# A change to a kernel

A Trainium2 kernel in raw Bass. Each change is traced through the code before it is run; then its result is given, and at the end why.

## The inputs

From the reference program:

~~~python
kernel_name = 'mk_conv_attn_hybrid_d2_conv_nchw1024_r4_29b6e8'
~~~

The reference program's inputs, by name, type and shape:

~~~text
x: float32 [16, 256, 14, 14]
L0_conv_w1: float32 [64, 256, 1, 1]
L0_conv_b1: float32 [64]
L0_conv_g1: float32 [64]
L0_conv_be1: float32 [64]
L0_conv_w2: float32 [64, 64, 3, 3]
L0_conv_b2: float32 [64]
L0_conv_g2: float32 [64]
L0_conv_be2: float32 [64]
L0_conv_w3: float32 [256, 64, 1, 1]
L0_conv_b3: float32 [256]
L0_conv_g3: float32 [256]
L0_conv_be3: float32 [256]
L0_conv_residual_scale: float32 [1]
L1_attn_w_qkv: float32 [256, 768]
L1_attn_w_out: float32 [256, 256]
L1_attn_b_out: float32 [256]
L1_ffn_gate_w: float32 [256, 8]
L1_ffn_gate_b: float32 [8]
L1_ffn_w1: float32 [8, 256, 1024]
L1_ffn_b1: float32 [8, 1024]
L1_ffn_w2: float32 [8, 1024, 256]
L1_ffn_b2: float32 [8, 256]
~~~

## The kernel

This version passes the check below. Parts that the changes do not touch are left out, as marked.

~~~python
from contextlib import ExitStack
import concourse.bass as bass
from concourse import mybir
F32 = mybir.dt.float32
I32 = mybir.dt.int32
FR = mybir.dt.float32r
U32 = mybir.dt.uint32
ALU = mybir.AluOpType
ACT = mybir.ActivationFunctionType
X = mybir.AxisListType.X
B, C, HW, SIDE = 16, 256, 196, 14
TOKENS = B * HW
MID = 64
HALF = HW // 2
TILES = B * 2
CHUNKS = 8
CW = 2 * HW
HEADS, DH = 16, 16
E, FF = 8, 1024
BN_EPS = LN_EPS = 1e-5
COLS = -(-TOKENS // 128) + 1
NONE = E * COLS
ROW = C + E + 1
SLOTS = (2 * TOKENS - E) // 128 + E
W1HI, W1LO, W2HI, W2LO = 0, 2 * FF, 4 * FF, 6 * FF
WSET = 8 * FF
BSET = FF + C
UNITS = 2 * E
UW = 2 * FF
EARLY = 2
LAG = {"in": 0, "norm": 1, "qkv": 2, "soft": 3, "ctx": 4, "out": 5, "norm2": 6}
STEPS = {
    "in": {"vec": ["mix0", "mix1"], "act": ["relu0", "relu1", "keep"], "pe": ["turn"]},
    "norm": {"vec": ["stat0", "stat1", "agg0", "agg1"], "act": ["norm0", "norm1", "xT"], "pe": ["xT"], "pool": ["bias"]},
    "qkv": {"pe": ["v", "q", "k"]},
    "soft": {"vec": ["kneg", "qmax", "qsub", "qsum", "qrec", "krec"],
             "act": ["v", "kexp0", "kexp1", "qexp", "kT"], "pe": ["kT"], "pool": ["q"]},
    "ctx": {"vec": ["ctx0", "ctx1"], "act": ["proj"], "pe": ["ctx", "proj"]},
    "out": {"vec": ["add"], "pe": ["out"]},
    "norm2": {"vec": ["stat0", "stat1", "agg0", "agg1"], "act": ["norm0", "norm1", "xT"], "pe": ["xT", "logits"]},
    "root": {"vec": ["eps", "seed", "guess"] + [f"newton{k}{m}" for k in range(3) for m in range(3)] + ["shift"]},
    "route": {"vec": ["bias", "max", "sub", "sum", "top0", "top1", "top2", "top3", "at0", "at1", "at2", "at3",
# ... lines 43 to 46 left out
ROUTE_LAG = 8
SLOTS_A = B + 9
RING = 8
XR, YS = 8, 4
SOON = 4
def after(stage, engine, name, i):
    steps = STEPS[stage][engine]
    return i * len(steps) + steps.index(name) + 1
def moe_block(nc, x, w1t, w2t, w3t, norms, res_scale, wqkv, wout, bout, gate_w, gate_b, ew1, ew2, eb, out):
    split_w = nc.dram_tensor("split_weights", [E, 128, 2, 2 * UW], F32, kind="Internal").ap()
    norm_rows = nc.dram_tensor("rows_by_expert", [128 * (NONE + 1), ROW], F32, kind="Internal").ap()
    ctx = ExitStack()
    with ctx:
        def sb(name, shape, dt=F32):
            return ctx.enter_context(nc.sbuf_tensor(name, shape, dt))
        def sem(name):
            return ctx.enter_context(nc.semaphore(name))
        img = sb("img", [128, B, 4 * HW])
# ... lines 65 to 120 left out
        with ExitStack() as scope:
            def mem(name, shape, dt=F32):
                return scope.enter_context(nc.sbuf_tensor(name, shape, dt))
# ... lines 124 to 133 left out
        with ExitStack() as scope:
            def mem(name, shape):
                return scope.enter_context(nc.sbuf_tensor(name, shape, F32))
# ... lines 137 to 155 left out
        ps = ctx.enter_context(nc.psum_tensor("ps", [128, 8, 512], F32))
# ... lines 157 to 174 left out
        S = {st: {en: sem(f"{st}_steps_of_{en}") for en in STEPS[st]} for st in STEPS}
# ... lines 176 to 204 left out
        s_go = sem("adding_may_start")
        ps_chunk = lambda c, n=128: ps[0:n, c, 0:CW]
        block = ctx.enter_context(nc.Block())
        def wait_for(eng, stage, engine, name, i):
            if i >= 0:
                eng.wait_ge(S[stage][engine], after(stage, engine, name, i))
        @block.sync
        def _(sp):
# ... lines 213 to 223 left out
            def rest_made(u):
                if u < EARLY:
                    sp.wait_ge(s_lo, u + 1)
                else:
                    sp.wait_ge(s_lo_vec, u - EARLY + 1)
            def load_matrix(u):
                if u >= 2:
                    rest_made(u - 2)
                src = ew1[u // 2] if u % 2 == 0 else ew2[u // 2]
                sp.dma_start(raw[u % 2].rearrange("p (k f) -> p k f", k=2 if u % 2 == 0 else 8),
                             src.rearrange("(k p) f -> p k f", p=128)).then_inc(s_raw[u % 2], 16)
            def store_parts(u):
                sp.wait_ge(s_hi, u + 1)
                rest_made(u)
                sp.dma_start(split_w[u // 2, :, u % 2, :],
                             wset[:, (u % 2) * 3 * UW + UW:(u % 2 + 1) * 3 * UW].bitcast(F32)).then_inc(s_split[u % 2], 16)
# ... lines 240 to 243 left out
            sp.dma_start(gw[:, :, :], gate_w.rearrange("(k p) n -> p k n", p=128)).then_inc(s_wa, 16)
            for j in range(2):
                sp.dma_start(bo2[:, j, :], bout.rearrange("(a n) -> a n", a=1).to_broadcast([HALF, C])).then_inc(s_wa, 16)
            for j in range(4):
                sp.dma_start(gb[:, j, :], gate_b.rearrange("(a n) -> a n", a=1).to_broadcast([HALF, E])).then_inc(s_wa, 16)
            def load_expert(e, end=None):
                p, w = e % 2, WSET // WPARTS
                if e:
                    sp.wait_ge(s_w, LOAD_E * e)
                for n in range(WPARTS):
                    if end is not None and n == 0:
                        sp.wait_ge(s_hb, end * 2)
                    if end is not None and n == WPARTS // 2:
                        sp.wait_ge(s_y1, end)
                    sp.dma_start(wset[:, p * WSET + n * w:p * WSET + (n + 1) * w].bitcast(F32),
                                 split_w[e].rearrange("p m n -> p (m n)")[:, n * w:(n + 1) * w]).then_inc(s_w, 16)
                sp.dma_start(bset[:, p * BSET:(p + 1) * BSET],
                             eb[e:e + 1, :].to_broadcast([128, BSET])).then_inc(s_w, 16)
            sp.wait_ge(s_const, NCONST)
            sp.dma_start(norm_rows[128 * NONE:128 * (NONE + 1), :], padrow[:, :]).then_inc(s_ends, 16)
            sp.dma_start(out[TOKENS:TOKENS + 128, :], padrow[:, 0:C]).then_inc(s_padw, 16)
            def split_step(u):
                store_parts(u)
                if u + 2 < UNITS:
                    load_matrix(u + 2)
            for u in range(EARLY):
                split_step(u)
            for n in range(SLOTS_A):
                if n + EARLY < UNITS:
                    split_step(n + EARLY)
                i = n - LAG["out"]
                if 0 <= i < B:
                    wait_for(sp, "out", "vec", "add", i)
                    sp.dma_start(out[i * HW:(i + 1) * HW, :].rearrange("(j p) d -> p j d", p=HALF),
                                 img[0:HALF, i, 0:2 * C].rearrange("p (j d) -> p j d", j=2)).then_inc(s_res, 16)
                if n == UNITS - EARLY:
                    for a in range(2):
                        sp.wait_ge(s_split[a], 16 * UNITS // 2)
                    load_expert(0)
                if n == UNITS - EARLY + 2:
                    load_expert(1)
            sp.wait_ge(s_ends, 16)
            sp.wait_ge(s_tab, 1)
            for e in range(E):
                at = sp.value_load(pad_at[0:1, e:e + 1], min_val=0, max_val=128 * (NONE - 1))
                sp.dma_start(norm_rows[bass.ds(at, 128), :], padrow[:, :]).then_inc(s_ends, 16)
            sp.wait_ge(s_tab, TAB_STEPS)
            ends = [sp.value_load(last_tile[0:1, e - 2:e - 1], min_val=1, max_val=SLOTS) for e in range(2, E)]
            for e in range(2, E):
                load_expert(e, ends[e - 2])
        @block.gpsimd
        def _(pool):
            count = [0]
            def built(ins):
                ins.then_inc(s_const, 1)
                count[0] += 1
                pool.wait_ge(s_const, count[0])
            built(pool.memset(pad[:, :].bitcast(F32), 0.0))
            for t, v in ((ident, 0.0), (ones, 1.0), (upper, 1.0), (heads, 1.0), (padrow, 0.0)):
                built(pool.memset(t[:, :], v))
            built(pool.memset(run[:, :, :], 0.0))
            built(pool.memset(lt[:, :, :], 1.0))
            built(pool.iota(tokid_i[:, :], pattern=[[HALF, TILES]], base=0, channel_multiplier=1))
            built(pool.iota(iot, pattern=[[1, 64]], base=0, channel_multiplier=0))
            built(pool.affine_select(out=ident[:, :], in_=ident[:, :], compare_op=ALU.not_equal, fill=1.0,
                                     base=0, pattern=[[-1, 128]], channel_multiplier=1))
            built(pool.affine_select(out=upper[:, :], in_=upper[:, :], compare_op=ALU.is_gt, fill=0.0,
                                     base=0, pattern=[[1, HALF]], channel_multiplier=-1))
            hv = heads[:, :].rearrange("p (h d) -> p h d", d=DH)
            built(pool.affine_select(out=hv, in_=hv, compare_op=ALU.is_ge, fill=0.0,
                                     base=0, pattern=[[-DH, 8], [0, DH]], channel_multiplier=1))
            built(pool.affine_select(out=hv, in_=hv, compare_op=ALU.is_ge, fill=0.0,
                                     base=DH - 1, pattern=[[DH, 8], [0, DH]], channel_multiplier=-1))
            built(pool.affine_select(out=lt[:, :, :], in_=lt[:, :, :], compare_op=ALU.is_ge, fill=0.0,
                                     base=0, pattern=[[1, E], [-1, E]], channel_multiplier=0))
            built(pool.iota(padrow[:, C + E:ROW].bitcast(I32), pattern=[[0, 1]], base=TOKENS, channel_multiplier=1))
            built(pool.tensor_copy(iotf[:, :], iot))
            for j in range(4):
                built(pool.tensor_copy(expert_id[:, j, :], iot[0:HALF, 0:E]))
            for j in range(4):
                built(pool.tensor_scalar(expert_row[:, j, :], expert_id[:, j, :], float(128 * COLS), None, ALU.mult))
            assert count[0] == NCONST
            def split_rest(u):
                a = u % 2
                pool.wait_ge(s_hi, u + 1)
                pool.tensor_tensor(part_lo[a], raw[a], part_hi[a].bitcast(F32), ALU.subtract).then_inc(s_lo, 1)
            pool.wait_ge(s_wh, 2)
            pool.tensor_tensor(w2c[:, :, 1, :], w2s[:, :, :], w2c[:, :, 0, :].bitcast(F32),
                               ALU.subtract).then_inc(s_wl, 1)
            pool.tensor_tensor(w3l[:, :], w3s[:, :], w3h[:, :].bitcast(F32), ALU.subtract).then_inc(s_wl, 1)
            pool.wait_ge(s_pl, CHUNKS)
            for u in range(EARLY):
                split_rest(u)
            def norm_bias(i):
                wait_for(pool, "norm", "act", "norm1", i)
                t = img[0:HALF, i, 0:2 * C]
                pool.tensor_tensor(t, t, bo2[:, :, :].rearrange("p j d -> p (j d)"), ALU.add).then_inc(S["norm"]["pool"], 1)
            def soft_q(i):
                p = i % 2
                wait_for(pool, "soft", "vec", "qrec", i)
                wait_for(pool, "ctx", "pe", "ctx", i - 2)
                pool.tensor_tensor(qn[:, p, :].rearrange("p (g d) -> p g d", d=DH),
                                   qe[:, p, :].rearrange("p (g d) -> p g d", d=DH),
                                   qr[:, p, 2, :].unsqueeze(2).to_broadcast([HALF, 2 * HEADS, DH]),
                                   ALU.mult).then_inc(S["soft"]["pool"], 1)
            def send_rows(g, j):
                at = 2 * g % RING + j
                if j == 0:
                    wait_for(pool, "route", "vec", "scale", g)
                    wait_for(pool, "norm2", "act", "norm1", 2 * g + 1)
                    pool.tensor_copy(rows[:, at:at + 2, :, C + E:ROW].bitcast(I32).rearrange("p i j r -> p (i j r)"),
                                     tokid_i[:, 4 * g:4 * g + 4]).then_inc(s_tok, 1)
                    pool.wait_ge(s_tok, g + 1)
                    wait_for(pool, "route", "vec", "slots", g)
                for h in range(2):
                    for k in range(2):
                        t = 2 * j + h
                        pool.indirect_dma_start(norm_rows, bass.IndirectOffsetOnAxis(slot[:, g % 2, k, t:t + 1], 0),
                                                rows[:, at, h, :], None).then_inc(s_rows[g % (RING // 2)], 16)
            pool.wait_ge(s_wa, 9 * 16)
            for n in range(SLOTS_A):
                if 0 <= n - LAG["norm"] < B:
                    norm_bias(n - LAG["norm"])
                if 0 <= n - LAG["soft"] < B:
                    soft_q(n - LAG["soft"])
                if n >= ROUTE_LAG + 2:
                    send_rows((n - ROUTE_LAG - 2) // 2, n % 2)
            send_rows(B // 2 - 1, 1)
            pool.wait_ge(s_res, 16 * B)
            pool.wait_ge(s_padw, 16)
            def add_rows(i, r):
                pool.wait_ge(s_y, i + 1)
                if not isinstance(i, int) or i >= 1:
                    pool.wait_ge(s_add, i * 16)
                pool.sem_inc(s_go, 1)
                pool.indirect_dma_start(out, bass.IndirectOffsetOnAxis(xr[:, r % XR, C + E:ROW].bitcast(U32), 0), ys[:, r % YS, :], None,
                                        compute_op=ALU.add).then_inc(s_add, 16)
            pool.sem_inc(s_go, YS)
            for i in range(SLOTS):
                add_rows(i, i)
            pool.wait_ge(s_add, 16 * SLOTS)
        @block.scalar
        def _(act):
            def split_leading(u):
                a = u % 2
                act.wait_ge(s_raw[a], 16 * (u // 2 + 1))
                if u >= 2:
                    act.wait_ge(s_split[a], 16 * (u // 2))
                act.copy(part_hi[a], raw[a]).then_inc(s_hi, 1)
            for m in range(2):
                act.dma_start(w1s[:, :, m * MID:(m + 1) * MID],
                              w1t.rearrange("(k p) m -> p k m", p=128)).then_inc(s_w1, 16)
            act.wait_ge(s_wc, 16 * NCW)
            act.copy(w2c[:, :, 0, :], w2s[:, :, :]).then_inc(s_wh, 1)
            act.copy(w3h[:, :], w3s[:, :]).then_inc(s_wh, 1)
            for u in range(2):
                split_leading(u)
            def apply(layer, c):
                if layer or c >= 2:
                    act.wait_ge(s_pl, CHUNKS * layer + c - 1)
                n = (128, MID)[layer]
                act.activation(relu[0:n, c % 2, :], ps_chunk(c, n), ACT.Relu, bias=coef[0:n, layer, 1, 0:1],
                               scale=coef[0:n, layer, 0, 0:1]).then_inc(s_ca, 1)
            act.wait_ge(s_fin, 1)
            for c in range(CHUNKS):
                apply(0, c)
            act.wait_ge(s_sp, 1)
            act.activation(rs[:, 2:3], rs[:, 1:2], ACT.Exp, scale=-1.0).then_inc(s_sp, 1)
            act.wait_ge(s_sp, 3)
            act.activation(rs[:, 4:5], rs[:, 3:4], ACT.Ln).then_inc(s_sp, 1)
            for c in range(CHUNKS):
                act.wait_ge(s_conv, CHUNKS + c + 1)
                if c >= 2:
                    act.wait_ge(s_cs, c - 1)
                act.copy(cr[0:MID, c % 2, :], ps[MID:128, c, 0:CW]).then_inc(s_cr, 1)
            act.wait_ge(s_fin, 2)
            for c in range(CHUNKS):
                apply(1, c)
            for c in range(CHUNKS):
                for h in range(2):
                    act.wait_ge(s_conv, 2 * CHUNKS + 2 * c + h + 1)
                    act.copy(img[:, 2 * c:2 * c + 2, (2 + h) * HW:(3 + h) * HW],
                             ps_chunk((2 * c + h) % 8).rearrange("p (b n) -> p b n", b=2)).then_inc(s_ca, 1)
            def in_relu(i):
                p = i % 2
                for k in range(2):
                    wait_for(act, "in", "vec", f"mix{k}", i)
                    act.activation(tc[:, p, k, :], tc[:, p, k, :], ACT.Relu,
                                   bias=coef[:, 2, 1, k:k + 1]).then_inc(S["in"]["act"], 1)
            def in_keep(i):
                wait_for(act, "norm", "vec", "stat1", i)
                act.copy(img[0:HALF, i, 0:2 * C], psT[0:HALF, :]).then_inc(S["in"]["act"], 1)
            def normalise(stage, which, i, n, out):
                act.wait_ge(S["root"]["vec"], n * len(STEPS["root"]["vec"]))
                for j in range(2):
                    act.activation(out[j], img[0:HALF, i, j * C:(j + 1) * C], ACT.Identity,
                                   scale=sm[:, n % 2, 1, which, j:j + 1],
                                   bias=sm[:, n % 2, 3, which, j:j + 1]).then_inc(S[stage]["act"], 1)
            def norm_norm(i, n):
                wait_for(act, "norm", "pe", "xT", i - 2)
                normalise("norm", 0, i, n, [xh[:, i % 2, j, :] for j in range(2)])
            def norm2_norm(i, n):
                if i >= RING:
                    g = (i - RING) // 2
                    act.wait_ge(s_rows[g % (RING // 2)], 128 * (g // (RING // 2) + 1))
                normalise("norm2", 1, i, n, [rows[:, i % RING, j, 0:C] for j in range(2)])
            def norm_xT(i):
                wait_for(act, "norm", "pe", "xT", i)
                wait_for(act, "qkv", "pe", "k", i - 2)
                act.copy(xT[:, i % 2, :, :].rearrange("p k n -> p (k n)"), psX[:, 0:CW]).then_inc(S["norm"]["act"], 1)
            def soft_v(i):
                wait_for(act, "qkv", "pe", "v", i)
                wait_for(act, "out", "pe", "out", i - 3)
                act.copy(vT[:, i % 3, :, :].rearrange("p k n -> p (k n)"), psV[:, 0:CW]).then_inc(S["soft"]["act"], 1)
            def soft_exps(i):
                p = i % 2
                wait_for(act, "soft", "vec", "kneg", i)
                wait_for(act, "soft", "pe", "kT", i - 2)
                for h in range(2):
                    act.activation(ek[:, p, h, :], psK[:, h * HW:(h + 1) * HW], ACT.Exp, bias=kx[:, p, 0, h:h + 1],
                                   accum_out=kx[:, p, 1, h:h + 1]).then_inc(S["soft"]["act"], 1)
                wait_for(act, "soft", "vec", "qsub", i)
                act.activation(qe[:, p, :], qe[:, p, :], ACT.Exp, scale=float(DH) ** -0.5).then_inc(S["soft"]["act"], 1)
            def soft_kT(i):
                p = i % 2
                wait_for(act, "soft", "pe", "kT", i)
                wait_for(act, "ctx", "pe", "ctx", i - 2)
                act.copy(ekt[:, p, :, :].rearrange("p j d -> p (j d)"), psE[0:HALF, :]).then_inc(S["soft"]["act"], 1)
            def ctx_proj(i):
                wait_for(act, "ctx", "pe", "proj", i)
                wait_for(act, "out", "pe", "out", i - 2)
                act.copy(pr[:, i % 2, :, :].rearrange("p k d -> p (k d)"), psE[:, :]).then_inc(S["ctx"]["act"], 1)
            def norm2_xT(i):
                wait_for(act, "norm2", "pe", "xT", i)
                wait_for(act, "norm2", "pe", "logits", i - 2)
                act.copy(xT2[:, i % 2, :, :].rearrange("p k n -> p (k n)"), psL[:, 0:CW]).then_inc(S["norm2"]["act"], 1)
            def route_exp(g):
                wait_for(act, "route", "vec", "sub", g)
                act.activation(rt[:, 0], rt[:, 0], ACT.Exp).then_inc(S["route"]["act"], 1)
            for n in range(SLOTS_A):
                for stage, do in (("soft", soft_v), ("soft", soft_exps), ("in", in_relu),
                                  ("soft", soft_kT), ("norm2", lambda i: norm2_norm(i, n)),
                                  ("norm", lambda i: norm_norm(i, n))):
                    if 0 <= n - LAG[stage] < B:
                        do(n - LAG[stage])
                if n >= ROUTE_LAG and n % 2 == 0 and (n - ROUTE_LAG) // 2 < B // 2:
                    route_exp((n - ROUTE_LAG) // 2)
                for stage, do in (("in", in_keep), ("ctx", ctx_proj)):
                    if 0 <= n - LAG[stage] < B:
                        do(n - LAG[stage])
                if n + EARLY < UNITS:
                    split_leading(n + EARLY)
                for stage, do in (("norm", norm_xT), ("norm2", norm2_xT)):
                    if 0 <= n - LAG[stage] < B:
                        do(n - LAG[stage])
            act.activation(rs[:, 2:3], rs[:, 1:2], ACT.Gelu)
            act.wait_ge(s_tab, TAB_ROWS)
            for a in range(RING // 2 - 1):
                act.wait_ge(s_rows[a], 128 * len(range(a, B // 2, RING // 2)))
            act.wait_ge(s_padw, 16)
            blocks = norm_rows.rearrange("(c p) r -> c p r", p=128)
            def load_rows(i, r):
                column = act.value_load(tbi[0:1, 1, bass.ds(i, 1)], min_val=0, max_val=NONE)
                if i < SOON:
                    last, ends = (act.value_load(latei[0:1, k, i:i + 1], min_val=m, max_val=16 * E + m)
                                  for k, m in enumerate((128, 16)))
                    act.wait_ge(s_rows[RING // 2 - 1], last)
                    act.wait_ge(s_ends, ends)
                if i == SOON:
                    act.wait_ge(s_rows[RING // 2 - 1], 256)
                    act.wait_ge(s_ends, 16 + 16 * E)
                if not isinstance(i, int) or i >= XR:
                    act.wait_ge(s_go, i - XR + 2 + YS)
                act.dma_start(xr[:, r % XR, :], blocks[bass.ds(column, 1), :, :].rearrange("c p r -> (c p) r")
                              ).then_inc(s_xr[r % XR], 16)
            def turned(i, p):
                act.wait_ge(s_eT, i + 1)
                act.copy(xrTh[:, p, :], ps[:, 0, 0:C]).then_inc(s_xhi, 1)
            def gelu(i, p):
                for h in range(2):
                    act.wait_ge(s_hb, 2 * i + h + 1)
                    act.activation(hb[:, p, h * 512:(h + 1) * 512], hb[:, p, h * 512:(h + 1) * 512],
                                   ACT.Gelu).then_inc(s_ge, 1)
            def turned_hidden(i, p):
                for h in range(2):
                    act.wait_ge(s_hT, 2 * i + h + 1)
                    act.copy(hTh[:, p, h * 512:(h + 1) * 512], ps[:, 3 + h, :]).then_inc(s_hhi, 1)
            def act_slot(m, r):
                st = isinstance(m, int)
                p = r % 2
                if not st or 0 <= m - 2 < SLOTS:
                    turned_hidden(m - 2, p)
                if not st or m < SLOTS:
                    turned(m, p)
                if not st or 0 <= m - 1 < SLOTS:
                    gelu(m - 1, 1 - p)
                if not st or m + 3 < SLOTS:
                    load_rows(m + 3, r + 3)
            for i in range(3):
                load_rows(i, i)
            for m in range(SLOTS + 2):
                act_slot(m, m % XR)
        @block.tensor
        def _(pe):
            pe.wait_ge(s_w1, 32)
            for c in range(CHUNKS):
                if c % 2 == 0:
                    pe.wait_ge(s_x[c // 2], 32)
                for k in range(2):
                    last = pe.matmul(ps_chunk(c), w1s[:, k, :], img[:, 2 * c:2 * c + 2, k * HW:(k + 1) * HW],
                                     start=(k == 0), stop=(k == 1))
                last.then_inc(s_conv, 1)
            pv = pad[:, :].rearrange("p (b r c) -> p b r c", b=B, c=16)
            pe.wait_ge(s_wl, 2)
            for c in range(CHUNKS):
                pe.wait_ge(s_pl, c + 1)
                for t in range(9):
                    r, d = t // 3, t % 3
                    last = pe.matmul(ps_chunk(c), w2c[:, t, :, :].rearrange("p a o -> p (a o)"),
                                     pv[:, 2 * c:2 * c + 2, r:r + SIDE, d:d + SIDE],
                                     start=(t == 0), stop=(t == 8))
                last.then_inc(s_conv, 1)
            for c in range(CHUNKS):
                for h in range(2):
                    n = 2 * c + h
                    pe.wait_ge(s_ca, CHUNKS + n + 1 if n < 8 else 2 * CHUNKS + n - 7)
                    pe.wait_ge(s_pl, CHUNKS + c + 1)
                    for k, w in enumerate((w3h, w3l)):
                        last = pe.matmul(ps_chunk(n % 8), w[:, h * 128:(h + 1) * 128], mid2[:, c * CW:(c + 1) * CW],
                                         start=(k == 0), stop=(k == 1))
                    last.then_inc(s_conv, 1)
            pe.wait_ge(s_wa, 9 * 16)
            pe.wait_ge(s_const, NCONST)
            pe.wait_ge(s_ca, 4 * CHUNKS)
            def in_turn(i):
                p = i % 2
                wait_for(pe, "in", "act", "relu1", i)
                wait_for(pe, "in", "act", "keep", i - 1)
                wait_for(pe, "norm", "vec", "stat1", i - 1)
                for j in range(2):
                    for k in range(2):
                        last = pe.transpose(psT[0:HALF, j * C + k * 128:j * C + (k + 1) * 128],
                                            tc[:, p, k, j * HALF:(j + 1) * HALF], ident[:, :])
                last.then_inc(S["in"]["pe"], 1)
            def norm_xT(i):
                p = i % 2
                wait_for(pe, "norm", "act", "norm1", i)
                wait_for(pe, "norm", "act", "xT", i - 1)
                if i > ROUTE_LAG and i % 2:
                    wait_for(pe, "route", "vec", "pos", (i - ROUTE_LAG) // 2)
                for k in range(2):
                    for j in range(2):
                        last = pe.transpose(psX[:, k * HW + j * HALF:k * HW + (j + 1) * HALF],
                                            xh[:, p, j, k * 128:(k + 1) * 128], ident[0:HALF, 0:HALF])
                last.then_inc(S["norm"]["pe"], 1)
            def qkv_q(i):
                p = i % 2
                wait_for(pe, "norm", "act", "xT", i)
                wait_for(pe, "soft", "vec", "qsub", i - 1)
                for j in range(2):
                    for k in range(2):
                        last = pe.matmul(psQ[0:HALF, j * C:(j + 1) * C], xT[:, p, k, j * HALF:(j + 1) * HALF],
                                         wq[:, k, 0:C], start=(k == 0), stop=(k == 1))
                last.then_inc(S["qkv"]["pe"], 1)
            def qkv_kv(i, dst, off, free):
                p = i % 2
                wait_for(pe, "norm", "act", "xT", i)
                wait_for(pe, "soft", "act", free, i - 1)
                for h in range(2):
                    for k in range(2):
                        last = pe.matmul(dst[:, h * HW:(h + 1) * HW], wq[:, k, off + h * 128:off + (h + 1) * 128],
                                         xT[:, p, k, :], start=(k == 0), stop=(k == 1))
                last.then_inc(S["qkv"]["pe"], 1)
            def soft_kT(i):
                p = i % 2
                wait_for(pe, "soft", "act", "kexp1", i)
                wait_for(pe, "ctx", "act", "proj", i - 2)
                for j in range(2):
                    for h in range(2):
                        last = pe.transpose(psE[0:HALF, j * C + h * 128:j * C + (h + 1) * 128],
                                            ek[:, p, h, j * HALF:(j + 1) * HALF], ident[:, :])
                last.then_inc(S["soft"]["pe"], 1)
            def ctx_ctx(i):
                p = i % 2
                wait_for(pe, "soft", "act", "kT", i)
                wait_for(pe, "soft", "pool", "q", i)
                wait_for(pe, "out", "vec", "add", i - 1)
                for h in range(2):
                    for j in range(2):
                        last = pe.matmul(psC[:, h * 128:(h + 1) * 128], ekt[:, p, j, h * 128:(h + 1) * 128],
                                         qn[:, p, j * C + h * 128:j * C + (h + 1) * 128], start=(j == 0), stop=(j == 1))
                last.then_inc(S["ctx"]["pe"], 1)
            def ctx_proj(i):
                p = i % 2
                wait_for(pe, "ctx", "vec", "ctx1", i)
                wait_for(pe, "soft", "act", "kT", min(i + 1, B - 1))
                for h in range(2):
                    last = pe.matmul(psE[:, h * C:(h + 1) * C], cT[:, p, h, :], wo[:, h, :], start=True, stop=True)
                last.then_inc(S["ctx"]["pe"], 1)
            def out_out(i):
                wait_for(pe, "ctx", "act", "proj", i)
                for j in range(2):
                    for h in range(2):
                        last = pe.matmul(psC[0:HALF, j * C:(j + 1) * C], vT[:, i % 3, h, j * HALF:(j + 1) * HALF],
                                         pr[:, i % 2, h, :], start=(h == 0), stop=(h == 1))
                last.then_inc(S["out"]["pe"], 1)
            def norm2_xT(i):
                wait_for(pe, "norm2", "act", "norm1", i)
                wait_for(pe, "norm2", "act", "xT", i - 1)
                if i % 2 == 0:
                    wait_for(pe, "route", "vec", "bias", i // 2 - 1)
                for k in range(2):
                    for j in range(2):
                        last = pe.transpose(psL[:, k * HW + j * HALF:k * HW + (j + 1) * HALF],
                                            rows[:, i % RING, j, k * 128:(k + 1) * 128], ident[0:HALF, 0:HALF])
                last.then_inc(S["norm2"]["pe"], 1)
            def norm2_logits(i):
                wait_for(pe, "norm2", "act", "xT", i)
                wait_for(pe, "route", "vec", "bias", i // 2 - 1)
                for j in range(2):
                    at = CW + ((i % 2) * 2 + j) * E
                    for k in range(2):
                        last = pe.matmul(psL[0:HALF, at:at + E], xT2[:, i % 2, k, j * HALF:(j + 1) * HALF],
                                         gw[:, k, :], start=(k == 0), stop=(k == 1))
                last.then_inc(S["norm2"]["pe"], 1)
            def route_rank(g):
                wait_for(pe, "route", "vec", "both", g)
                wait_for(pe, "norm", "act", "xT", min(2 * g + ROUTE_LAG, B - 1))
                pe.matmul(psX[0:HALF, CW:CW + 32], upper[:, :], rt[:, 4].rearrange("p t e -> p (t e)"),
                          start=True, stop=False)
                for t in range(3):
                    pe.matmul(psX[0:HALF, CW + (t + 1) * E:CW + 32], ones[:, 0:HALF],
                              rt[:, 4, t:t + 1, :].to_broadcast([HALF, 3 - t, E]), start=False, stop=False)
                pe.matmul(psX[0:HALF, CW:CW + 32], ones[:, 0:HALF],
                          run[:, g % 2, :].unsqueeze(1).to_broadcast([HALF, 4, E]),
                          start=False, stop=True).then_inc(S["route"]["pe"], 1)
            for n in range(SLOTS_A):
                if n == SLOTS_A - 1:
                    wait_for(pe, "route", "vec", "run", B // 2 - 1)
                    wait_for(pe, "soft", "act", "v", B - 1)
                    pe.matmul(psV[:, E:2 * E], ones[:, :], run[:, (B // 2 + 1) % 2, :], start=True, stop=True)
                    pe.matmul(psV[:, 0:E], ones[:, :], run[:, (B // 2) % 2, :], start=True, stop=True).then_inc(s_cntp, 1)
                for stage, do in (("out", out_out), ("qkv", lambda i: qkv_kv(i, psV, 2 * C, "v"))):
                    if 0 <= n - LAG[stage] < B:
                        do(n - LAG[stage])
                if n >= ROUTE_LAG + 2 and n % 2 == 0 and n < SLOTS_A:
                    route_rank((n - ROUTE_LAG - 2) // 2)
                for stage, lag, do in (("norm2", 1, norm2_logits), ("soft", 0, soft_kT), ("ctx", 0, ctx_ctx), ("qkv", 0, qkv_q),
                                       ("in", 0, in_turn), ("ctx", 0, ctx_proj), ("qkv", 0, lambda i: qkv_kv(i, psK, C, "kexp1")),
                                       ("norm", 0, norm_xT), ("norm2", 0, norm2_xT)):
                    if 0 <= n - LAG[stage] - lag < B:
                        do(n - LAG[stage] - lag)
            def x_turn(i, b, late):
                pe.wait_ge(s_xr[b], (i // XR + 1) * 16 if isinstance(i, int) else late)
                if not isinstance(i, int) or i >= 1:
                    pe.wait_ge(s_xlo, i)
                for k in range(2):
                    last = pe.transpose(ps[:, 0, k * 128:(k + 1) * 128], xr[:, b, k * 128:(k + 1) * 128], ident[:, :])
                last.then_inc(s_eT, 1)
            def products(dst, hi, lo, parts, column, to_rest, width):
                for k in range(parts):
                    for n, (rows_k, rest) in enumerate(((hi, 0), (hi, to_rest), (lo, 0))):
                        last = pe.matmul(dst, rows_k[:, k * 128:(k + 1) * 128], wset[:, bass.ds(column(k) + rest, width)],
                                         start=(k == 0 and n == 0), stop=(k == parts - 1 and n == 2))
                return last
            def expert_of(i):
                return pe.value_load(tbi[0:1, 0, bass.ds(i, 1)], min_val=0, max_val=E - 1)
            def experts_of(g):
                six = pe.value_load(packedi[0:1, bass.ds(g, 1)], min_val=0, max_val=8 ** 6 - 1)
                return [(six >> (3 * n)) & (E - 1) for n in range(6)]
            def hidden(i, p, e):
                off = (e & 1) * WSET
                pe.wait_ge(s_xlo, i + 1)
                for h in range(2):
                    if not isinstance(i, int) or i >= 1:
                        pe.wait_ge(s_hb, 2 * i - 1 + h)
                    products(ps[:, 1 + h, :], xrTh[:, p, :], xrTl[:, p, :], 2,
                             lambda k: off + W1HI + k * FF + h * 512, W1LO - W1HI, 512).then_inc(s_h, 1)
            def h_turn(i, p):
                for h in range(2):
                    pe.wait_ge(s_ge, 2 * i + h + 1)
                    if not isinstance(i, int) or i >= 1:
                        pe.wait_ge(s_hlo, 2 * i - 1 + h)
                    for k in range(4):
                        last = pe.transpose(ps[:, 3 + h, k * 128:(k + 1) * 128],
                                            hb[:, p, h * 512 + k * 128:h * 512 + (k + 1) * 128], ident[:, :])
                    last.then_inc(s_hT, 1)
            def expert_out(i, p, e):
                off = (e & 1) * WSET
                pe.wait_ge(s_hlo, 2 * i + 2)
                if not isinstance(i, int) or i >= 1:
                    pe.wait_ge(s_y1, i)
                products(ps[:, 5, 0:C], hTh[:, p, :], hTl[:, p, :], 8,
                         lambda k: off + W2HI + k * C, W2LO - W2HI, C).then_inc(s_yp, 1)
            pe.wait_ge(s_tab, TAB_STEPS)
            def pe_slot(m, b, before=None, e=None, late=None):
# ... lines 740 to 760 left out
        def _(dve):
            V, I = nc.vector, s_sp
            done = [0]
            def chain(ins):
                ins.then_inc(s_cst, 1)
                done[0] += 1
                dve.wait_ge(s_cst, done[0])
            def stat(ins):
                ins.then_inc(s_cst, 1)
                done[0] += 1
            def coefficients(m, parts, halves, mult=None):
                P, H = slice(0, parts), slice(0, halves)
# ... lines 773 to 838 left out
            def fill():
                for one in chains:
                    next(one, None)
            def in_mix(i):
                p = i % 2
                wait_for(dve, "in", "pe", "turn", i - 2)
                for k in range(2):
                    V.scalar_tensor_tensor(out=tc[:, p, k, :], in0=img[:, i, (2 + k) * HW:(3 + k) * HW],
                                           scalar=coef[:, 2, 0, k:k + 1], in1=img[:, i, k * HW:(k + 1) * HW],
                                           op0=ALU.mult, op1=ALU.add).then_inc(S["in"]["vec"], 1)
                    fill()
            def stats(stage, which, i, n, source):
                p = n % 2
                for j in range(2):
                    V.bn_stats(stt[:, which, p, j, :], source[:, j * C:(j + 1) * C]).then_inc(S[stage]["vec"], 1)
                    fill()
                for j in range(2):
                    wait_for(dve, stage, "vec", f"stat{j}", i)
                    V.bn_aggr(mv[:, which, p, j, :], stt[:, which, p, j, :]).then_inc(S[stage]["vec"], 1)
                fill()
                wait_for(dve, stage, "vec", "agg1", i)
            def inverse_roots(n, lo, hi):
                def root(ins):
                    ins.then_inc(S["root"]["vec"], 1)
                    r[0] += 1
                W, q = slice(lo, hi), n % 2
                v, y, t, m = (sm[:, q, a, W, :] for a in range(4))
                if n >= 3:
                    wait_for(dve, "norm", "act", "norm1", min(n - 3, B - 1))
                    wait_for(dve, "norm2", "act", "norm1", n - 2 - LAG["norm2"])
                root(V.tensor_scalar(v, mv[:, W, q, :, 1], LN_EPS, None, ALU.add))
                yield
# ... lines 871 to 889 left out
            def soft_maxes(i):
                p = i % 2
                wait_for(dve, "qkv", "pe", "k", i)
                wait_for(dve, "ctx", "vec", "ctx1", i - 2)
                V.tensor_reduce(kx[:, p, 0, :], psK[:, 0:CW].rearrange("p (h n) -> p h n", h=2), X,
                                ALU.max, negate=True).then_inc(S["soft"]["vec"], 1)
# ... lines 896 to 905 left out
            def soft_sums(i):
                p = i % 2
                wait_for(dve, "soft", "act", "qexp", i)
                V.tensor_reduce(qr[:, p, 1, :], qe[:, p, :].rearrange("p (g d) -> p g d", d=DH), X,
                                ALU.add).then_inc(S["soft"]["vec"], 1)
                fill()
                wait_for(dve, "soft", "vec", "qsum", i)
                V.reciprocal(qr[:, p, 2, :], qr[:, p, 1, :]).then_inc(S["soft"]["vec"], 1)
                fill()
                V.reciprocal(kx[:, p, 2, :], kx[:, p, 1, :]).then_inc(S["soft"]["vec"], 1)
            def ctx_ctx(i):
                p = i % 2
                wait_for(dve, "soft", "vec", "krec", i)
                wait_for(dve, "ctx", "pe", "ctx", i)
                for h in range(2):
                    V.scalar_tensor_tensor(out=cT[:, p, h, :], in0=psC[:, h * 128:(h + 1) * 128],
                                           scalar=kx[:, p, 2, h:h + 1], in1=heads[:, :],
                                           op0=ALU.mult, op1=ALU.mult).then_inc(S["ctx"]["vec"], 1)
            def out_add(i):
                wait_for(dve, "out", "pe", "out", i)
                wait_for(dve, "norm", "pool", "bias", i)
                V.tensor_tensor(img[0:HALF, i, 0:2 * C], psC[0:HALF, :], img[0:HALF, i, 0:2 * C],
                                ALU.add).then_inc(S["out"]["vec"], 1)
            def split_rest(u):
                a = u % 2
                dve.wait_ge(s_hi, u + 1)
                V.tensor_tensor(part_lo[a], raw[a], part_hi[a].bitcast(F32), ALU.subtract).then_inc(s_lo_vec, 1)
            r = [0]
            def over(v, k=E):
                return v.unsqueeze(2).to_broadcast([HALF, 4, k])
            L, ones2, both, comb, pos = rt[:, 0], rt[:, 2:4], rt[:, 4], rt[:, 5], rt[:, 6]
            def step(name, g, reads=None):
                if reads is not None:
                    wait_for(dve, "route", "vec", reads, g)
                assert after("route", "vec", name, g) == done_r[0] + 1
                done_r[0] += 1
                return S["route"]["vec"], 1
            done_r = [0]
            def route_choose(g):
                v = rv[:, g % 2]
                wait_for(dve, "norm2", "pe", "logits", 2 * g + 1)
                sig = step("bias", g)
                V.tensor_tensor(L, psL[0:HALF, CW:CW + 32].rearrange("p (t e) -> p t e", e=E), gb[:, :, :],
                                ALU.add).then_inc(*sig)
                yield
                sig = step("max", g, "bias")
                V.tensor_reduce(v[:, 0, :], L, X, ALU.max).then_inc(*sig)
                yield
                sig = step("sub", g, "max")
                V.tensor_tensor(L, L, over(v[:, 0, :]), ALU.subtract).then_inc(*sig)
# ... lines 956 to 1018 left out
            def link(ins):
                ins.then_inc(s_tab, 1)
                tab[0] += 1
# ... lines 1022 to 1096 left out
            for n in range(SLOTS_A):
                i = {stage: n - LAG[stage] for stage in LAG}
                on = {stage: 0 <= i[stage] < B for stage in LAG}
                g = (n - ROUTE_LAG) // 2
                pair = 0 <= g < B // 2
                if n % 2 == 1 and pair:
                    chains[1] = route_top(g)
                if on["norm"]:
                    wait_for(dve, "in", "pe", "turn", i["norm"])
                    stats("norm", 0, i["norm"], n, psT[0:HALF, :])
                if on["norm2"]:
                    wait_for(dve, "out", "vec", "add", i["norm2"])
                    stats("norm2", 1, i["norm2"], n, img[0:HALF, i["norm2"], :])
                if on["norm"] or on["norm2"]:
                    chains[0] = inverse_roots(n, 0 if on["norm"] else 1, 2 if on["norm2"] else 1)
                    fill()
                if on["soft"]:
# ... lines 1114 to 1123 left out
                for _ in chains[0]:
                    next(chains[1], None)
                if on["ctx"]:
                    ctx_ctx(i["ctx"])
                    fill()
                if n % 2 == 0 and pair:
# ... lines 1130 to 1142 left out
            def turned_hidden(i, p):
                for h in range(2):
                    dve.wait_ge(s_hhi, 2 * i + h + 1)
                    part = slice(h * 512, (h + 1) * 512)
                    V.tensor_tensor(hTl[:, p, part], ps[:, 3 + h, :], hTh[:, p, part].bitcast(F32),
                                    ALU.subtract).then_inc(s_hlo, 1)
            def turned(i, p, e):
                dve.wait_ge(s_w, e * LOAD_E + LOAD_E)
                dve.wait_ge(s_xhi, i + 1)
                V.tensor_tensor(xrTl[:, p, :], ps[:, 0, 0:C], xrTh[:, p, :].bitcast(F32), ALU.subtract).then_inc(s_xlo, 1)
            def expert_of(i):
                return dve.value_load(tbi[0:1, 0, bass.ds(i, 1)], min_val=0, max_val=E - 1)
            def experts_of(g):
                six = dve.value_load(packedi[0:1, bass.ds(g, 1)], min_val=0, max_val=8 ** 6 - 1)
                return [(six >> (3 * n)) & (E - 1) for n in range(6)]
            def bias_hidden(i, p, e):
                off = (e & 1) * BSET
                for h in range(2):
                    dve.wait_ge(s_h, 2 * i + h + 1)
                    V.tensor_tensor(hb[:, p, h * 512:(h + 1) * 512], ps[:, 1 + h, :],
                                    bset[:, bass.ds(off + h * 512, 512)], ALU.add).then_inc(s_hb, 1)
            def finish(i, p, b, e):
                off = (e & 1) * BSET
                dve.wait_ge(s_yp, i + 1)
                V.tensor_tensor(yb[:, p, :], ps[:, 5, 0:C], bset[:, bass.ds(off + FF, C)], ALU.add).then_inc(s_y1, 1)
                if not isinstance(i, int) or i >= 2:
                    dve.wait_ge(s_go, i + 2)
                dve.wait_ge(s_y1, i + 1)
                dve.wait_ge(s_meta, i + 1)
                V.tensor_scalar(ys[:, b % YS, :], yb[:, p, :], meta[:, p:p + 1], None, ALU.mult).then_inc(s_y, 1)
            def keep_row_ends(i, p, b, late):
                dve.wait_ge(s_xr[b], (i // XR + 1) * 16 if isinstance(i, int) else late)
                if not isinstance(i, int) or i >= 2:
                    dve.wait_ge(s_y, i - 1)
                if not isinstance(i, int) or i >= 1:
                    dve.wait_ge(s_meta, i)
                V.tensor_tensor(wsel[:, :], xr[:, b, C:C + E],
                                is_expert[:, bass.ds(i, 1), :].rearrange("p a e -> p (a e)"), ALU.mult).then_inc(s_ws, 1)
                dve.wait_ge(s_ws, i + 1)
                V.tensor_reduce(meta[:, p:p + 1], wsel[:, :], X, ALU.add).then_inc(s_meta, 1)
# ... lines 1183 to 1206 left out
NCONST = 25
WPARTS = 4
LOAD_E = 16 * (WPARTS + 1)
NCW = 6
MAGIC = 0x5F3759DF + 1
TAB_ROWS = 21
TAB_STEPS = 34
_NAMES = ["x", "w1t", "w2t", "w3t", "norms", "res_scale", "wqkv", "wout", "bout", "gate_w", "gate_b", "ew1", "ew2", "eb"]
def kernel(x, L0_conv_w1, L0_conv_b1, L0_conv_g1, L0_conv_be1, L0_conv_w2, L0_conv_b2, L0_conv_g2, L0_conv_be2,
# ... lines 1216 to 1239 left out
    for name, value in zip(_NAMES, values):
        a = np.ascontiguousarray(value)
        arrays[f"in_{name}"] = a
        args.append(nc.dram_tensor(f"in_{name}", a.shape, mybir.dt.from_np(a.dtype), kind="ExternalInput").ap())
    args.append(nc.dram_tensor("out_0", (TOKENS + 128, C), F32, kind="ExternalOutput").ap())
# ... lines 1245 to 1249 left out
~~~

## The check

Each version is built for the chip and then run in the instruction-level simulator with its race detector on. The run must end, and the outputs must be finite and agree with the reference within bounds. A version can fail by a data race, a semaphore race, a deadlock, NaN or inf, wrong values, a read of memory that it has not written, or a refusal by the build. The simulator fills memory that was never written with NaN and refuses most reads of bytes that still belong to an earlier tile. The race detector takes semaphore waits and drains, with what follows from them, as order. Queue order serves between TensorE's matmuls and transposes, except in the row-tile case below; on another engine it does not order a compute instruction's write after an earlier compute instruction's read, whatever the distance. It also counts as data races, when nothing orders them, two engines on one PSUM bank and 32-partition quadrant, reads included; two matmuls from different row tiles of one tiling mode into one bank and quadrant; and two Pool instructions in which different Q7 cores both read or both write the same 16 partitions, the cores being counted from each operand's start partition. A wait on an engine's compute instruction covers its earlier compute instructions. Most reads of SBUF or PSUM bytes last written under another tensor's name are refused, padding included.

## Change 1, to the kernel above

~~~diff
--- before.py
+++ after.py
@@ -441,6 +441,7 @@
                                    bias=sm[:, n % 2, 3, which, j:j + 1]).then_inc(S[stage]["act"], 1)
             def norm_norm(i, n):
                 wait_for(act, "norm", "pe", "xT", i - 2)
+                wait_for(act, "in", "act", "keep", i)
                 normalise("norm", 0, i, n, [xh[:, i % 2, j, :] for j in range(2)])
             def norm2_norm(i, n):
                 if i >= RING:
@@ -483,17 +484,14 @@
             for n in range(SLOTS_A):
                 for stage, do in (("soft", soft_v), ("soft", soft_exps), ("in", in_relu),
                                   ("soft", soft_kT), ("norm2", lambda i: norm2_norm(i, n)),
-                                  ("norm", lambda i: norm_norm(i, n))):
+                                  ("norm", lambda i: norm_norm(i, n)), ("ctx", ctx_proj)):
                     if 0 <= n - LAG[stage] < B:
                         do(n - LAG[stage])
                 if n >= ROUTE_LAG and n % 2 == 0 and (n - ROUTE_LAG) // 2 < B // 2:
                     route_exp((n - ROUTE_LAG) // 2)
-                for stage, do in (("in", in_keep), ("ctx", ctx_proj)):
-                    if 0 <= n - LAG[stage] < B:
-                        do(n - LAG[stage])
                 if n + EARLY < UNITS:
                     split_leading(n + EARLY)
-                for stage, do in (("norm", norm_xT), ("norm2", norm2_xT)):
+                for stage, do in (("norm", norm_xT), ("norm2", norm2_xT), ("in", in_keep)):
                     if 0 <= n - LAG[stage] < B:
                         do(n - LAG[stage])
             act.activation(rs[:, 2:3], rs[:, 1:2], ACT.Gelu)
~~~

### Trace

1. Hunk 1: `norm_norm` gains `wait_for(act, "in", "act", "keep", i)`, a wait on `S["in"]["act"]`. Hunk 2: `ctx_proj` (reads `psE`, writes `pr`) moves ahead of `route_exp` (`rt[:, 0]`). `in_keep` (reads `psT`, writes `img[0:HALF, i, 0:2 * C]`) moves behind `split_leading`, `norm_xT` and `norm2_xT`.

2. Added wait value. `STEPS["in"]["act"]` has three names, so keep(i) is 3i+3: 3 for i=0, 24 for i=7, 48 for i=15. Act slot i+1 first runs `in_relu(i+1)`, then `norm_norm(i)`. keep(i) was issued at the end of slot i, before both, so the wait never precedes its own producer.

3. Can relu0(i+1) meet that wait in place of keep(i)? The queue issues relu0(i), relu1(i), keep(i), relu0(i+1), and the Trainium skill's PSUM page calls the ScalarE queue strict FIFO. The count reaches 3i+3 only with keep(i), and a wait on that compute instruction covers ScalarE's earlier compute instructions. The order of increments on this semaphore is what it was.

4. Does keep(n) close a cycle from its later place? It waits for stat1(n), made at the start of DVE slot n+1 after turn(n). It now also follows act `norm_xT(n-1)` and `norm2_xT(n-6)`, which need the last two PE groups of slot n. The waiters on keep(n) are PE `in_turn(n+1)`, in PE slot n+1 behind those groups, and `norm_norm(n)` in act slot n+1. Neither was ahead of the moved work.

5. Trips. n=0: mix(0), relu, turn(0), then DVE slot 1 stat1(0), keep(0)=3, and `norm_norm(0)` at act slot 1. n=10: PE `norm_xT(9)` waits for pos(0) after rank(0). The placement of pos on DVE is left out (`route_slots`). If it ran as late as DVE slot 11, the printed waits ahead of it include turn(10), norm1(8) and k(8), all independent of keep(10). A need for qexp(8) lies in act slot 11, already behind act xT(9) in the old order. n=15: keep(15) needs DVE slot 16, which starts on turn(15). No loop appears.

6. Does `ctx_proj` before `route_exp` stall? At n=8, `ctx_proj(4)` needs PE proj(4), which needs DVE ctx1(4) and act kT(5); `soft_kT(5)` is earlier in act slot 8. DVE calls `ctx_ctx(4)` before its even-slot branch. That branch is partly left out, but sub(0) needs logits(1), whose PE place is earlier than proj(4), and nothing printed makes ctx1(4) need exp(0). n=19 has only ctx_proj(15), with `min(i + 1, B - 1)` naming kT(15).

7. Storage at the moved `ctx_proj`: `pr[:, i % 2]` is guarded by out(i-2). PE kT(i) overwrites `psE` only after proj(i-2), and PE proj(i) follows act kT(i+1). These waits did not depend on keep.

8. The old keep put DVE slot n ahead of the copies behind it. Which copies leaned on that? `norm_xT(n-1)` reads `psX`; odd PE xT above 8 waits for pos, and rank(g) waits for act xT(2g+8), so DVE's rank read stays apart in that bank. `norm2_xT` reads `psL`; PE xT2 of even i waits for bias(i//2-1), and logits(i) waits for act xT2(i). `xT` and `xT2` reuse waits for k(i-2) and logits(i-2).

9. `split_leading(n+2)` overwrites `part_hi[a]`. It waits for `s_split[a]`, whose store waited in `rest_made` for the subtraction of the previous use. It waits for `s_raw[a]` too. Its SP feeders belong to earlier slots, so being freed from keep(n) hurts nothing.

10. `psT` and `img`: keep(i) follows stat1(i), so DVE and ScalarE do not share the bank. `in_turn(i+1)` waits for keep(i). The mix(i) reads of `img` precede relu, turn and stat1, hence keep. `norm_norm(i)` reads `img` straight from keep, with fewer copies between, and the added wait orders that read. Pool `norm_bias(i)` waits for norm1(i), now behind keep(i).

11. Weighing: operands, shapes and arithmetic are unchanged, and no allocation is added. The riskiest access is the `norm_norm(i)` read of `img` after the delayed write, closed by `wait_for(act, "in", "act", "keep", i)`. The remaining doubt is in the omitted DVE placements. The forecast is a pass.

Verdict before the run: it passes the check (chance of passing: 92 in 100).

### Result

The version passed the check. It also gave the right result on a Trainium2 chip.

## Why change 1 passed

A near version failed with a data race:

~~~text
RaceCondition: Single-core race (core 0)
READ(img) without proper synchronization with prior op WRITE(img) which is Activation instruction #52, but this READ is only synchronized with Activation instructions through #51.
Prior Instruction I-1251 : ACT TensorCopy wait:S[norm_steps_of_vec]>=2 out=[dt.float32@img_set:[[12544, 98], [1, 512]]] in=[dt.float32@ps_set:[[4096, 98], [1, 512]]]  update:S[in_steps_of_act]++1
[cut]
~~~

From that version to this one:

~~~diff
--- before.py
+++ after.py
@@ -442,4 +442,5 @@
             def norm_norm(i, n):
                 wait_for(act, "norm", "pe", "xT", i - 2)
+                wait_for(act, "in", "act", "keep", i)
                 normalise("norm", 0, i, n, [xh[:, i % 2, j, :] for j in range(2)])
             def norm2_norm(i, n):
~~~

The place that could most easily have broken is the read of `img` in `normalise`, called by `norm_norm(i, n)`. Its bytes, `img[0:HALF, i, 0:2 * C]`, are written by `in_keep(i)` on the same ScalarE queue. The change moves that copy to the end of the slot, so `norm_norm(i)` now comes soon after it in the next slot. The line that keeps it right is `wait_for(act, "in", "act", "keep", i)`, a wait for 3i+3 on `S["in"]["act"]`, which keep(i) itself raises.

The near version lacks only that line. Its message names the pair's writer: an ACT TensorCopy from `ps_set` to `img_set` over 98 partitions and 512 elements, waiting for `S[norm_steps_of_vec]>=2` and raising `in_steps_of_act`. That is keep(0), since stat1(0) is step 2. The read is synchronized with Activation instructions only through #51, one short of the writer, #52. The message does not print the reader; likely it is the first activation of `norm_norm(0)`.

The deciding rule comes from the check and the message: queue order did not cover this close read after a write on ScalarE, and a semaphore wait gives the order. The Trainium skill's VectorE page adds a measured stale read on trn2 for a ScalarE accumulator output used as the next op's scale; for this pair on a chip, not run.

The trace in hindsight. The forecast was right. Step 10 decided it: the added wait orders the `img` read behind keep(i); steps 2 and 3 gave the value, 3i+3, and its only producer. Recounted: keep is 3, 24 and 48 for i = 0, 7 and 15, and at n=19, of the pair `ctx_proj` and `route_exp`, only `ctx_proj(15)` runs, with `min(i + 1, B - 1)` = 15. Steps 5 and 6 rested in part on left-out DVE lines (the placement of pos and the even-slot branch); the pass settles their deadlock doubt.

To carry over. When a copy is moved closer to a later reader on the same ScalarE queue, check that a semaphore wait or a drain, or what follows from them, still orders the reader behind that copy, such as a wait on a semaphore value which that copy itself raises; queue order alone did not count in the near version.
